# A change to a kernel

A Trainium2 kernel in raw Bass. Each change is traced through the code before it is run; then its result is given, and at the end why.

## The inputs

From the reference program:

~~~python
kernel_name = 'mk_gnn_resnorm_d4_gnn_r32_96f92c'
~~~

The reference program's inputs, by name, type and shape:

~~~text
x: float32 [50000, 128]
src: int32 [25000]
dst: int32 [25000]
edge_attr_128: float32 [25000, 128]
L0_gnn_W: float32 [128, 128]
L0_gnn_b: float32 [128]
L0_gnn_gamma: float32 [128]
L0_gnn_beta: float32 [128]
L1_gnn_weight: float32 [128, 128]
L1_gnn_bias: float32 [128]
L2_gnn_Wq: float32 [128, 128]
L2_gnn_bq: float32 [128]
L2_gnn_Wk: float32 [128, 128]
L2_gnn_bk: float32 [128]
L2_gnn_Wv: float32 [128, 128]
L2_gnn_bv: float32 [128]
L2_gnn_Wo: float32 [128, 128]
L2_gnn_bo: float32 [128]
L2_gnn_Wc: float32 [128, 8]
L2_gnn_bc: float32 [8]
L2_gnn_W1: float32 [128, 512]
L2_gnn_b1: float32 [512]
L2_gnn_W2: float32 [512, 128]
L2_gnn_b2: float32 [128]
L2_gnn_g1: float32 [128]
L2_gnn_be1: float32 [128]
L2_gnn_g2: float32 [128]
L2_gnn_be2: float32 [128]
L3_gnn_W: float32 [128, 128]
L3_gnn_b: float32 [128]
L3_gnn_alpha: float32 []
L3_gnn_gamma: float32 [128]
L3_gnn_beta: float32 [128]
~~~

## The kernel

This version passes the check below. Parts that the changes do not touch are left out, as marked.

~~~python
from contextlib import ExitStack
import concourse.bass as bass
from concourse import mybir
F32 = mybir.dt.float32
BF16 = mybir.dt.bfloat16
FP16 = mybir.dt.float16
I32 = mybir.dt.int32
ALU = mybir.AluOpType
ACT = mybir.ActivationFunctionType
AX = mybir.AxisListType
P = 128
D = 128
N = 50000
E = 25000
NH = 8
HD = D // NH
T = 200
EP = T * P
SC = 4
RE = P - 2
ET = T * RE
TB = 100
GT = 4
EG = T // GT
NJ = 8
NG = N // (P * NJ)
# ... lines 27 to 32 left out
def after(n, k=1):
# ... lines 34 to 39 left out
    def sb(self, stack, name, shape, dt=F32):
        return stack.enter_context(self.nc.sbuf_tensor(name, shape, dt))
# ... lines 42 to 48 left out
        def _(pool):
            for s in sems:
                pool.sem_clear(s)
# ... lines 52 to 54 left out
def ids_phase(k):
    nc = k.nc
    with ExitStack() as st:
        rows = k.sb(st, "ids_rows_i", [TB, 2, 2, P], I32)
# ... lines 59 to 69 left out
        stored = k.sem(st, "ids_stored")
# ... lines 71 to 110 left out
            def _(pe):
                pe.wait_ge(step, 3)
                for a in range(2):
                    for b in range(2):
                        nc.tensor.transpose(pt[:, a, 0, b * TB:(b + 1) * TB], rows_f[:, a, b, :], k.ident[0:TB, 0:TB])
                        last = nc.tensor.transpose(pt[:, a, 1, b * TB:(b + 1) * TB], low_f[:, a, b, :],
                                                   k.ident[0:TB, 0:TB])
                last.then_inc(turned, 1)
# ... lines 119 to 123 left out
        it = k.sb(st, "cst_iota", [P, P], I32)
# ... lines 125 to 130 left out
            def _(pool):
                nc.gpsimd.iota(it[:, :], pattern=[[1, P]], base=0, channel_multiplier=0).then_inc(made, 1)
                nc.gpsimd.iota(ih[:, :], pattern=[[1, NCOL]], base=0, channel_multiplier=0).then_inc(made, 1)
                nc.gpsimd.iota(ip[:, :], pattern=[[0, 1]], base=0, channel_multiplier=1).then_inc(made, 1)
# ... lines 135 to 158 left out
def count_phase(k):
    nc = k.nc
    with ExitStack() as st:
# ... lines 162 to 171 left out
        low_made = k.sem(st, "cnt_low_made")
# ... lines 173 to 176 left out
        filled = k.sem(st, "cnt_filled")
# ... lines 178 to 180 left out
            def _(sp):
                for table in (k.agg, k.x3):
                    fill(k, sp, table, k.zeros[:, :].rearrange("p (j d) -> p j d", j=NJ), filled)
                sp.wait_ge(filled, 32 * (NG + 1))
# ... lines 185 to 223 left out
            def _(act):
                act.wait_ge(step, 3)
                nc.scalar.activation(root[:, :], k.degree[:, :], ACT.Sqrt).then_inc(rooted, 1)
# ... lines 227 to 244 left out
def paced(eng, k, sem, value):
    eng.wait_ge(sem, value)
    eng.sem_inc(k.paces, 1)
LS = 5
US = 3
def rank_and_sum_phase(k, order, rows):
    nc = k.nc
    with ExitStack() as st:
# ... lines 253 to 261 left out
        eid = k.sb(st, "rank_eid", [P, T], I32)
# ... lines 263 to 265 left out
        sums = k.sb(st, "rank_sums", [P, US, GT, D])
        table = k.ps(st, "rank_table", [P, 512])
# ... lines 268 to 274 stand in the diff
        in0, out0 = list(k.gather_base), list(k.scatter_base)
        for g in range(EG):
            k.gather_base[g % SC] += 16 * GT
        for g in range(EG):
            k.scatter_base[g % US] += 16 * GT
        def landed(g):
            return in0[g % SC] + g // SC * 16 * GT + 16 * GT
        def stored(g):
            return out0[g % US] + g // US * 16 * GT + 16 * GT
        with nc.Block() as block:
            @block.sync
            def _(sp):
                def load_src(g):
                    if g >= 2:
                        sp.wait_ge(s["twinned"], (g - 1) * GT)
                    sp.dma_start(src_b[:, g % 2, :], k.src_row[g * (GT * P):(g + 1) * (GT * P)].partition_broadcast(P))\
                      .then_inc(s[f"src_ready{g % 2}"], 16)
                def load_dst(g):
                    if g >= 2:
                        sp.wait_ge(s["masked"], g - 1)
# ... lines 295 to 301 stand in the diff
                def gather(g):
                    if g >= SC:
                        pool.wait_ge(k.gathered[g % SC], landed(g - SC))
                    for t in range(g * GT, (g + 1) * GT):
                        nc.gpsimd.indirect_dma_start(
                            out=rows[:, t, :], out_offset=None, in_=k.x,
                            in_offset=bass.IndirectOffsetOnAxis(ap=k.node_idx[:, 0, t:t + 1], axis=0))\
                            .then_inc(k.gathered[g % SC], 16)
                def scatter(g):
                    pool.wait_ge(s["copied"], (g + 1) * GT)
                    for j in range(GT):
                        t = g * GT + j
                        nc.gpsimd.indirect_dma_start(
                            out=k.agg, out_offset=bass.IndirectOffsetOnAxis(ap=order.last_idx[:, t:t + 1], axis=0),
                            in_=sums[:, g % US, j, :], in_offset=None, bounds_check=N - 1, oob_is_err=False)\
                            .then_inc(k.scattered[g % US], 16)
# ... lines 318 to 321 left out
            def _(dve):
# ... lines 323 to 326 left out
                    nc.vector.tensor_copy(load4[:, :, a], k.id_col[:, 0, a, :]).then_inc(s["filled"], 1)
# ... lines 328 to 362 left out
                def masks(n):
# ... lines 364 to 369 left out
                    own, prev = (c[:, g * GT:g * GT + GT].unsqueeze(2).broadcast_to([P, GT, P])
# ... lines 371 to 446 left out
def order_phase(k, order, tag):
    nc = k.nc
    sorted_ = order.payload is not None
    with ExitStack() as st:
# ... lines 451 to 458 left out
        with nc.Block() as block:
            @block.sync
            def _(sp):
                if sorted_:
                    sp.dma_start(row4[:, :, :, :], order.payload.rearrange("(b r e) c -> r b e c", b=2, e=P))\
                      .then_inc(s["loaded"], 16)
                    sp.wait_ge(s["step"], 4)
                    sp.dma_start(order.id_row[0:EP].rearrange("(b r e) -> r b e", b=2, e=P), row3[:, :, 0, :])\
                      .then_inc(s["stored"], 16)
                    sp.dma_start(order.id_row[EP:EP + 1].rearrange("(r e) -> r e", r=1), minus[:, :])\
                      .then_inc(s["stored"], 16)
                    sp.wait_ge(s["stored"], 32)
                sp.dma_start(nxt[:, :, :], order.id_row[1:EP + 1].rearrange("(b r e) -> r b e", b=2, e=P))\
                  .then_inc(s["shifted"], 16)
                sp.wait_ge(s["shifted"], 16)
            @block.vector
            def _(dve):
                at = 0
                if sorted_:
# ... lines 478 to 487 left out
                    at = 9
# ... lines 489 to 505 left out
            def _(pe):
                if sorted_:
                    pe.wait_ge(s["step"], 4)
                    for c in range(3):
                        for b in range(2):
                            last = nc.tensor.transpose(pt[:, c, b * TB:(b + 1) * TB], row3[:, b, c, :],
                                                       k.ident[0:TB, 0:TB])
                    last.then_inc(s["turned"], 1)
                else:
                    pe.sem_inc(s["turned"], 1)
                pe.wait_ge(s["shifted"], 16)
                for b in range(2):
                    last = nc.tensor.transpose(pt[:, 3, b * TB:(b + 1) * TB], nxt[:, b, :], k.ident[0:TB, 0:TB])
                last.then_inc(s["turned"], 1)
        clear_semaphores(nc, list(s.values()))
SS = 3
def segment_sum_phase(k, order, table, width, index, dest, tag, weigh, project=None, bias=None,
# ... lines 523 to 525 left out
    with ExitStack() as st:
        rows = k.sb(st, tag + "_rows", [P, SS, GT, width])
# ... lines 528 to 530 left out
        vals = k.sb(st, tag + "_vals", [P, 2, GT, D]) if weigh else None
# ... lines 532 to 543 left out
        got, put = k.gathered, k.scattered
        in0, out0 = list(k.gather_base), list(k.scatter_base)
        if linear:
            got = [s[f"rows_in{u}"] for u in range(SS)]
# ... lines 548 to 552 left out
        def landed(g):
            if linear:
                return (g // SS + 1) * 16
            return in0[g % SS] + (g // SS + 1) * 16 * GT
        def stored(g):
            return out0[g % SS] + (g // SS + 1) * 16 * GT
# ... lines 559 to 561 left out
        with nc.Block() as block:
            @block.sync
            def _(sp):
                def load(g):
# ... lines 566 to 612 left out
            def _(dve):
                def masks(g):
# ... lines 615 to 618 left out
                    own, prev = (c[:, g * GT:g * GT + GT].unsqueeze(2).broadcast_to([P, GT, P])
# ... lines 620 to 661 left out
            def _(pe):
                def sum_up(g):
# ... lines 664 to 669 left out
                    for j in range(GT):
# ... lines 671 to 673 left out
                        own = vals[:, u, j, :] if weigh else rows[:, g % SS, j, :]
# ... lines 675 to 687 left out
                def product(g):
# ... lines 689 to 738 left out
def node_rows(table, n, p, width=D):
    at = slice(n * P * NJ, n * P * NJ + p * NJ) if isinstance(n, int) else bass.ds(n * (P * NJ), P * NJ)
    return table[at, :].rearrange("(p j) d -> p j d", p=p)
def tail(n):
    return P if n < NG else TAILP
class Linear:
    def __init__(self, k, st, tag, weight, bias=None, cols=NJ, out=None, spare=None):
# ... lines 746 to 751 left out
        self.copied = k.sem(st, tag + "_copied")
# ... lines 753 to 768 left out
    def product(self, pe, n, p):
# ... lines 770 to 781 left out
class Norm:
    STEPS = 4
    def __init__(self, k, st, tag, cols=NJ, eps=EPS, factor=1.0, slots=2, floor=None):
# ... lines 785 to 791 left out
        self.scaled = k.sem(st, tag + "_scaled")
# ... lines 793 to 835 left out
    def negate(self, dve, n, u, p):
        self.invert(dve, n, u, p)
        self.k.nc.vector.scalar_tensor_tensor(self.shift[0:p, u, :], self.mean[0:p, u, :], -1.0,
                                              self.scale[0:p, u, :], ALU.mult, ALU.mult).then_inc(self.shifted, 1)
# ... lines 840 to 846 left out
def moments_phase(k):
    nc = k.nc
    with ExitStack() as st:
# ... lines 850 to 869 left out
        def nth(n):
            return 16 * (n // YS + 1)
        with nc.Block() as block:
            @block.sync
            def _(sp):
                def load(n):
# ... lines 876 to 878 left out
                    sp.dma_start(x[0:p, u, :, :], node_rows(k.x, n, p)).then_inc(s[f"x_in{u}"], 16)
                    if n >= YS:
                        sp.wait_ge(s["made"], n - YS + 1)
                    sp.dma_start(agg[0:p, u, :, :], node_rows(k.agg, n, p)).then_inc(s[f"agg_in{u}"], 16)
                def store(n):
                    u, p = n % YS, tail(n)
                    sp.wait_ge(s["made"], n + 1)
                    sp.dma_start(node_rows(k.y, n, p), y[0:p, u, :, 0:D]).then_inc(s[f"stored{u}"], 16)
                load(0)
                sp.dma_start(w[:, :], k.a["L0_gnn_W"]).then_inc(s["wloaded"], 16)
                sp.dma_start(gb[:, 0, :], k.a["L0_gnn_gamma"].partition_broadcast(P)).then_inc(s["wloaded"], 16)
                sp.dma_start(gb[:, 1, :], k.a["L0_gnn_beta"].partition_broadcast(P)).then_inc(s["wloaded"], 16)
# ... lines 891 to 896 stand in the diff
                def make(n):
                    u, p = n % YS, tail(n)
                    dve.wait_ge(s["owned"], n + 1)
                    dve.wait_ge(s[f"agg_in{u}"], nth(n))
# ... lines 901 to 906 left out
                dve.wait_ge(s["summed"], 1)
# ... lines 908 to 930 left out
            def _(act):
                def own(n):
# ... lines 933 to 960 left out
                pe.sem_inc(s["summed"], 1)
# ... lines 962 to 972 left out
def load_constants(k, names):
    nc = k.nc
    with ExitStack() as st:
        got = k.sem(st, "const_got")
        with nc.Block() as block:
            @block.sync
            def _(sp):
                for dst, src in names:
                    sp.dma_start(dst, src).then_inc(got, 16)
                sp.wait_ge(got, 16 * len(names))
        clear_semaphores(nc, [got])
def split_biases(k, st, tag, biases, parts=None):
# ... lines 985 to 988 left out
    with ExitStack() as inner:
        step = k.sem(inner, tag + "_step")
        work = k.sb(inner, tag + "_work", [3, 5, D])
        half = k.sb(inner, tag + "_half", [3, 3, D], BF16)
# ... lines 993 to 1016 left out
CS = 4
def send_payloads(k, pool):
    def sent(g):
        return k.scatter_base[RF + g % 2] + g // 2 * 16 * GT + 16 * GT
    for g in range(EG):
        if g >= 2:
            pool.wait_ge(k.scattered[RF + g % 2], sent(g - 2))
        for t in range(g * GT, (g + 1) * GT):
            k.nc.gpsimd.indirect_dma_start(
                out=k.sorted4[:, :], out_offset=bass.IndirectOffsetOnAxis(ap=k.rank[:, t:t + 1], axis=0),
# ... lines 1027 to 1033 stand in the diff
        b1 = k.sb(st, "cap_b1", [3, D])
        load_constants(k, [(w1[:, :], k.a["L1_gnn_weight"]), (b1[:, :], k.a["L1_gnn_bias"].partition_broadcast(3))])
        gcn_b, caps_b = split_biases(k, st, "cap_bias", [k.gcn_c[0:3, :], b1[:, :]])
        x, y, u1, x1, cap = (k.sb(st, "cap_" + t, [P, CS, NJ, D]) for t in ("in", "y", "u", "x1", "cap"))
        square = k.sb(st, "cap_square", [P, 2, NJ, D])
        length = k.sb(st, "cap_length", [P, CS, 3, NJ * NH])
        conv_t, caps_t = (k.sb(st, f"cap_{t}_t", [P, 2, NJ, P]) for t in ("conv", "caps"))
# ... lines 1041 to 1050 stand in the diff
            @block.sync
            def _(sp):
                def load(n):
                    u, p = n % CS, tail(n)
                    if n >= CS:
                        sp.wait_ge(s["conv_turned"], n - CS + 1)
                    sp.dma_start(y[0:p, u, :, :], node_rows(k.y, n, p)).then_inc(s[f"y_in{u}"], 16)
                    if n >= CS:
                        sp.wait_ge(s["added"], n - CS + 1)
                    sp.dma_start(x[0:p, u, :, :], node_rows(k.x, n, p)).then_inc(s[f"x_in{u}"], 16)
                def store_x1(n):
                    u, p = n % CS, tail(n)
                    sp.wait_ge(s["normed"], n + 1)
                    sp.dma_start(node_rows(k.layer1, n, p, 2 * D)[:, :, 0:D], x1[0:p, u, :, :])\
                      .then_inc(s[f"x1_stored{u}"], 16)
                def store_cap(n):
                    u, p = n % CS, tail(n)
# ... lines 1068 to 1083 stand in the diff
                    nc.vector.tensor_reduce(length[0:p, u, 0, :],
                                            square[0:p, n % 2, :, :].rearrange("p j (h d) -> p (j h) d", h=NH), AX.X,
                                            ALU.add).then_inc(s["reduced"], 1)
                def scale(n):
                    u, p = n % CS, tail(n)
# ... lines 1089 to 1091 left out
                    for b in range(2):
                        half = cap[0:p, u, 4 * b:4 * b + 4, :].rearrange("p j (h d) -> p j h d", h=NH)
# ... lines 1094 to 1096 left out
                    ins.then_inc(s["scaled"], 1)
                def add(n):
                    u, p = n % CS, tail(n)
                    dve.wait_ge(s["conv_made"], n + 1)
# ... lines 1101 to 1108 left out
                def bend(n):
                    u, p = n % CS, tail(n)
                    dve.wait_ge(s["leaked"], n + 1)
                    for b in range(2):
                        half = cap[0:p, u, 4 * b:4 * b + 4, :]
# ... lines 1114 to 1159 left out
            def _(pe):
# ... lines 1161 to 1176 left out
                def product(what, freed, turned, weight, bias, out):
# ... lines 1178 to 1199 left out
        self.own, self.far, self.last = (k.sb(st, "w_" + x, [P, T], I32) for x in ("own", "far", "last"))
def wide_order_phase(k, wide):
    nc = k.nc
    with ExitStack() as st:
# ... lines 1204 to 1210 left out
        real = k.sb(st, "wo_real", [P, 1])
# ... lines 1212 to 1221 left out
            def _(sp):
                for rows, first in ((row4, 0), (next4, 1)):
                    sp.dma_start(rows[:, :, :, :], k.sorted4[first:first + ET, :]
                                 .rearrange("(b r e) c -> r b e c", b=2, e=RE)).then_inc(s["loaded"], 16)
# ... lines 1226 to 1241 left out
                v.tensor_copy(row3[:, :, 2, 0:RE], next4[:, :, :, 0]).then_inc(s["rows"], 1)
# ... lines 1243 to 1294 left out
RT = 2 * GT
RU = T // RT
RF = 3
def pipeline(units, *stages):
    for m in range(units + max(lag for _, lag in stages)):
        for stage, lag in stages:
            if 0 <= m - lag < units:
                stage(m - lag)
def routing_phase(k, wide, steps):
    nc = k.nc
    with ExitStack() as st:
        def sb(name, shape, dt=F32):
            return k.sb(st, "ro_" + name, shape, dt)
        mask = sb("mask", [P, RF, RT, RE])
        far = sb("far", [P, RF, RT, D])
# ... lines 1310 to 1315 left out
        end_out = sb("end_out", [2, RT, D])
        part = sb("part", [TB, 2, 2, D])
        total = sb("total", [TB, 2, 2, D])
        acc = [k.ps(st, f"ro_acc{u}", [P, RT, D]) for u in range(2)]
        end_ps = k.ps(st, "ro_end", [P, RT, D])
        total_ps = k.ps(st, "ro_total_ps", [P, 2, 2, D])
# ... lines 1322 to 1336 stand in the diff
        own, sent = y, far
        real = slice(0, RE)
        def by_head(ap):
            return ap.rearrange("p t (h d) -> p t h d", h=NH)
        def per_head(ap, p=P):
            return ap.rearrange("p (t h) -> p t h", h=NH).unsqueeze(3).broadcast_to([p, RT, NH, HD])
        def flat(ap):
            return ap.rearrange("p t d -> p (t d)")
        def nth(n):
            return n // RF * 16 + 16
# ... lines 1347 to 1354 left out
        with nc.Block() as block:
            @block.sync
            def _(sp):
                def put_ends(step):
                    def stage(n):
                        sp.wait_ge(s["end_copied"], step * RU + n + 1)
                        for lo, hi in end_pieces(n):
                            for a in range(2):
                                sp.dma_start(part[lo % TB:lo % TB + hi - lo, a, lo // TB, :],
                                             end_out[a:a + 1, lo - tile(n, 0):hi - tile(n, 0), :])\
                                  .then_inc(s["part_put"], 16)
                    return stage
                def load_row(n):
                    u = n % RF
                    if n >= RF:
                        sp.wait_ge(s[f"mask_kept{u}"], nth(n - RF))
# ... lines 1371 to 1376 stand in the diff
                    sp.dma_start(k.masks[n], flat(mask[:, u, :, :])).then_inc(s[f"mask_kept{u}"], 16)
# ... lines 1378 to 1384 stand in the diff
                def load(step):
                    def load_masks(n):
                        g, u = (step - 1) * RU + n, ((step - 1) * RU + n) % RF
                        if g >= RF:
                            sp.wait_ge(s["summed"], g - RF + 1)
                        sp.dma_start(flat(mask[:, u, :, :]), k.masks[n]).then_inc(s[f"mask_in{u}"], 16)
                    def load_pairs(n):
                        g, u = (step - 1) * RU + n, ((step - 1) * RU + n) % RF
                        if g >= RF:
                            sp.wait_ge(s["dotted"], RU + g - RF + 1)
                        sp.dma_start(flat(far[:, u, :, :]), k.far[n]).then_inc(s[f"far_in{u}"], 16)
                        if g >= RF:
                            sp.wait_ge(s["valued"], RU + g - RF + 1)
                        sp.dma_start(flat(both[:, u, :, :]), k.both[n]).then_inc(s[f"both_in{u}"], 16)
                    return load_masks, load_pairs
                def hand(step):
                    sp.wait_ge(s["total_copied"], step + 1)
                    for a in range(2):
                        for b in range(2):
                            sp.dma_start(k.vals[RE + a:RE + a + 1, b * TB:(b + 1) * TB, :], total[:, a, b, :])\
                              .then_inc(s["handed_put"], 16)
                for step in range(1, steps + 1):
# ... lines 1407 to 1414 left out
                    if step < steps:
                        pairs(0)
                        pipeline(RU, (lambda n: masks(n + RF) if n + RF < RU else None, 0),
                                 (lambda n: pairs(n + 1) if n + 1 < RU else None, 0), (put_ends(step), 3))
                    else:
                        pipeline(RU - RF, (lambda n: masks(n + RF), 0))
            @block.gpsimd
# ... lines 1422 to 1439 stand in the diff
                        g, u = (step - 1) * RU + n, ((step - 1) * RU + n) % RF
                        pool.wait_ge(s[f"both_in{u}"], nth(g))
                        pool.wait_ge(s["weighed"], RU + g + 1)
                        pool.wait_ge(s["summed"], g + 1)
                        nc.gpsimd.tensor_tensor(by_head(k.vals[real, n * RT:(n + 1) * RT, :]),
                                                by_head(both[real, u, :, :]), per_head(weight[real, n % 2, :], RE),
# ... lines 1446 to 1449 left out
                def scatter(n):
                    u = n % RF
                    pool.wait_ge(s["sent"], n + 1)
                    for j in range(RT):
                        t = tile(n, j)
                        nc.gpsimd.indirect_dma_start(
                            out=k.layer1_halves, out_offset=bass.IndirectOffsetOnAxis(ap=wide.last[real, t:t + 1], axis=0),
                            in_=sent[real, u, j, :], in_offset=None, bounds_check=2 * N - 1, oob_is_err=False)\
                            .then_inc(s[f"put{u}"], 16)
                pipeline(RU, (scatter, 0))
                for u in range(RF):
                    pool.wait_ge(s[f"put{u}"], k.scatter_base[u])
            @block.vector
            def _(dve):
                v = nc.vector
                v.memset(far[:, :, :, :], 0.0).then_inc(s["blank"], 1)
# ... lines 1466 to 1472 stand in the diff
                    if n >= 1:
                        dve.wait_ge(s["dotted"], n)
                    v.tensor_tensor(terms[:, :, :], far[:, u, :, :], own[:, w, :, :], ALU.mult).then_inc(s["product"], 1)
                    dve.wait_ge(s[f"rows{w}"], n // 2 * 16 + 16)
                    ids = wide.id_col[:, n * RT:(n + 1) * RT].unsqueeze(2).broadcast_to([P, RT, RE])
                    v.tensor_tensor(mask[:, u, :, :], mask[:, u, :, :], ids, ALU.is_equal).then_inc(s["mask_made"], 1)
                    dve.wait_ge(s["product"], n + 1)
                    if n >= 2:
                        dve.wait_ge(s["weighed"], n - 1)
                    v.tensor_reduce(dots[:, w, :], terms[:, :, :].rearrange("p t (h d) -> p (t h) d", h=NH), AX.X,
                                    ALU.add).then_inc(s["dotted"], 1)
# ... lines 1484 to 1642 left out
CE = CT * P
Q = NH * CH
# ... lines 1645 to 1667 left out
            def _(dve):
                v = nc.vector
                c = Chain(dve, s["step"], 4)
                c.begin(0)
                dve.wait_ge(s["made"], 1)
                c.link(v.tensor_tensor(b[:, :, :], ps[0:3, 0:3 * D].rearrange("p (i d) -> p i d", i=3),
                                       b[:, :, :], ALU.add))
                c.link(v.tensor_scalar(k.qkv_w[:, :, :], w[:, :, :], g1[:, 0:1], None, ALU.mult))
                c.link(v.tensor_scalar(k.qkv_w[:, 0, :], k.qkv_w[:, 0, :], HD ** -0.5, None, ALU.mult))
                c.link(v.tensor_scalar(b[:, 0, :], b[:, 0, :], HD ** -0.5, None, ALU.mult))
                c.end()
            @block.tensor
            def _(pe):
                nc.tensor.matmul(ps[0:3, 0:3 * D], be1[:, :], w[:, :, :].rearrange("p i d -> p (i d)"), start=True,
                                 stop=True).then_inc(s["made"], 1)
# ... lines 1683 to 1685 left out
def scores_phase(k, o):
    nc = k.nc
    C = 2 * GT
    with ExitStack() as st:
        rows = k.sb(st, "sc_rows", [P, SC, C, 2 * D])
# ... lines 1691 to 1713 left out
        with nc.Block() as block:
            @block.sync
            def _(sp):
                edge_attr = k.a["edge_attr_128"]
                def load(g, i, u, p):
                    sp.wait_ge(s["attr_free"], g + 1)
                    if not isinstance(g, int) or g < full:
                        at = slice(g * (GT * P), (g + 1) * (GT * P)) if isinstance(g, int) else bass.ds(g * (GT * P), GT * P)
                        sp.dma_start(attr[:, u, :, :], edge_attr[at, :].rearrange("(t p) d -> p t d", p=P))\
                          .then_inc(s[f"attr{u}"], 16)
                    elif g == full:
                        at, left = full * GT * P, E - full * GT * P
# ... lines 1726 to 1732 left out
                def put(g, i, u, p):
                    sp.wait_ge(s["value"], g + 2)
                    at = slice(g * (GT * P), (g + 1) * (GT * P)) if isinstance(g, int) else bass.ds(g * (GT * P), GT * P)
                    sp.dma_start(k.values[at, 0:D].rearrange("(t p) d -> p t d", p=P), value[:, u, :, :])\
                      .then_inc(s[f"value_put{u}"], 16)
# ... lines 1738 to 1744 left out
            def _(pool):
                for g in range(EG):
                    if g >= SC:
                        pool.wait_ge(s["added"], g - SC + 1)
                    for c in range(2):
                        for j in range(GT):
                            t = g * GT + j
                            nc.gpsimd.indirect_dma_start(
                                out=rows[:, g % SC, c * GT + j, :], out_offset=None, in_=k.layer1,
                                in_offset=bass.IndirectOffsetOnAxis(ap=k.node_idx[:, c, t:t + 1], axis=0))\
                                .then_inc(k.gathered[g % SC], 16)
# ... lines 1756 to 1797 left out
                act.sem_inc(s["copied"], 1)
# ... lines 1799 to 1837 left out
        def sb(name, shape, dt=F32):
            return k.sb(st, "sm_" + name, shape, dt)
# ... lines 1840 to 1842 left out
        keep = sb("keep", [Q, 2, CE])
# ... lines 1844 to 1888 left out
                    v.tensor_copy(score[:, kt * P:(kt + 1) * P], t_ps[0:Q, kt % 4, :]).then_inc(s["copied"], 1)
# ... lines 1890 to 1967 left out
            def _(act):
                for j in range(NJ):
                    act.dma_start(bo_rows[:, j, :], k.a["L2_gnn_bo"].partition_broadcast(P)).then_inc(s["bo_loaded"], 16)
                act.wait_ge(s["bo_loaded"], 16 * NJ)
                fill(k, act, k.msum, bo_rows, s["msum_filled"])
                act.wait_ge(s["step"], softmax_phase.shifted)
                nc.scalar.activation(p[:, :], score[:, :], ACT.Exp).then_inc(s["exp"], 1)
# ... lines 1975 to 2001 left out
        def sb(name, shape):
            return k.sb(st, "si_" + name, shape)
# ... lines 2004 to 2016 left out
        s, sp, u = self.s, self.k.nc.sync, n % 2
# ... lines 2018 to 2024 left out
        s, sp, u = self.s, self.k.nc.sync, n % 2
# ... lines 2026 to 2048 left out
    def negate(self, n):
        if n <= NG:
            self.norm.negate(self.k.nc.vector, n, n % 2, tail(n))
# ... lines 2052 to 2083 left out
        def sb(name, shape):
            return k.sb(st, "tf_" + name, shape)
# ... lines 2086 to 2092 left out
        last_id = sb("last_id", [1, EG])
        unit = k.sb(st, "tf_unit", [1, 2, EG], I32)
# ... lines 2095 to 2110 left out
        in0, out0 = list(k.gather_base), list(k.scatter_base)
# ... lines 2112 to 2114 left out
        def fetched(g):
            return in0[g % XS] + g // XS * 16 * GT + 16 * GT
        def sent(g):
            return out0[g % RF] + g // RF * 16 * GT + 16 * GT
        def nth(n):
            return n // TL * 16 + 16
# ... lines 2121 to 2135 left out
                def landed(n):
                    sp.wait_ge(s[f"stored{n % 2}"], n // 2 * 16 + 16)
                    sp.sem_inc(s["landed"], 1)
# ... lines 2139 to 2144 left out
                def fetch(g):
                    if g >= XS:
                        pool.wait_ge(k.scattered[(g - XS) % RF], sent(g - XS))
                    blocks = pool.value_load(unit[0:1, 1, g:g + 1], min_val=1, max_val=NG + 1)
                    paced(pool, k, s["landed"], blocks)
                    for j in range(GT):
                        t = g * GT + j
                        nc.gpsimd.indirect_dma_start(
                            out=edge_x[:, g % XS, j, :], out_offset=None, in_=k.x3,
                            in_offset=bass.IndirectOffsetOnAxis(ap=src_idx[:, t:t + 1], axis=0))\
                            .then_inc(k.gathered[g % XS], 16)
# ... lines 2156 to 2172 left out
                v.tensor_copy(unit[:, 0, :], last_id[:, :]).then_inc(s["unit_step"], 1)
                dve.wait_ge(s["unit_step"], 1)
                v.tensor_scalar(unit[:, 1, :], unit[:, 0, :], 10, None, ALU.arith_shift_right).then_inc(s["unit_step"], 1)
                dve.wait_ge(s["unit_step"], 2)
                v.tensor_scalar(unit[:, 1, :], unit[:, 1, :], 1, NG + 1, ALU.add, ALU.min).then_inc(s["indexed"], 1)
# ... lines 2178 to 2274 left out
class OwnPart:
# ... lines 2276 to 2278 left out
        def sb(name, shape):
            return k.sb(st, "op_" + name, shape)
        self.w, self.w_t, self.bias, self.beta = sb("w", [P, D]), sb("w_t", [P, D]), sb("bias", [P, D]), sb("beta", [P, D])
        self.gamma, self.mix, self.floor = sb("gamma", [P, D]), sb("mix", [P, 4]), sb("floor", [P, NCOL])
        self.x3, self.part, self.own, self.shifted = (sb(x, [P, 2, NJ, D]) for x in ("x3", "part", "own", "shifted"))
# ... lines 2284 to 2308 left out
                def _(act):
                    nc.scalar.activation(mix[:, 1:2], mix[:, 0:1], ACT.Exp, scale=-1.0).then_inc(s["w_exp"], 1)
                @block.tensor
                def _(pe):
                    nc.tensor.transpose(w_ps[:, 0:D], self.w[:, :], k.ident[:, :]).then_inc(s["w_turned"], 1)
# ... lines 2314 to 2325 left out
    def load(self, n):
        s, sp, u = self.s, self.k.nc.sync, n % 2
# ... lines 2328 to 2335 left out
        s, sp, u = self.s, self.k.nc.sync, n % 2
# ... lines 2337 to 2349 left out
    def mix_in(self, n):
# ... lines 2351 to 2353 left out
        def wide(row):
# ... lines 2355 to 2393 left out
    def product(self, n):
        if n <= NG:
            self.conv.product(self.k.nc.tensor, n, tail(n))
ML = 3
def mean_layer_phase(k, own_part, out):
    nc = k.nc
    with ExitStack() as st:
        def sb(name, shape):
            return k.sb(st, "ml_" + name, shape)
        agg, own, shifted = (sb(x, [P, ML, NJ, D]) for x in ("agg", "own", "shifted"))
        z, scaled, total, res = (sb(x, [P, 2, NJ, D]) for x in ("z", "scaled", "total", "res"))
# ... lines 2405 to 2409 left out
        def nth(n):
            return n // ML * 16 + 16
        with nc.Block() as block:
            @block.sync
            def _(sp):
                def load(tile, table, what, free):
                    def stage(n):
# ... lines 2417 to 2419 left out
                        sp.dma_start(tile[0:p, u, :, :], node_rows(table, n, p)).then_inc(s[f"{what}_in{u}"], 16)
                    return stage
                def store(n):
                    sp.wait_ge(s["res_made"], n + 1)
                    sp.dma_start(node_rows(out, n, tail(n)), res[0:tail(n), n % 2, :, :]).then_inc(s[f"stored{n % 2}"], 16)
                pipeline(NG + 1, (load(agg, k.agg, "agg", conv.turned), 0), (load(own, k.own, "own", s["z_made"]), 0),
# ... lines 2426 to 2440 stand in the diff
                for norm in norms:
                    norm.prepare(dve)
                dve.sem_inc(conv.free, 1)
                def gather_up(n):
                    u, q, p = n % 2, n % ML, tail(n)
                    dve.wait_ge(s[f"own_in{q}"], nth(n))
                    dve.wait_ge(conv.made, n + 2)
                    if n >= 2:
                        dve.wait_ge(s["normed"], n - 1)
                    for b in range(2):
                        ins = v.tensor_tensor(z[0:p, u, 4 * b:4 * b + 4, :], own[0:p, q, 4 * b:4 * b + 4, :],
                                              conv.out[b][0:p, :, :], ALU.add)
                    ins.then_inc(s["z_made"], 1)
# ... lines 2454 to 2459 stand in the diff
                    dve.wait_ge(s["gained"], n + 1)
                    if n >= 2:
                        dve.wait_ge(s["res_made"], n - 1)
                    v.tensor_tensor(total[0:p, u, :, :], scaled[0:p, u, :, :], shifted[0:p, q, :, :],
                                    ALU.add).then_inc(s["added"], 1)
                    dve.wait_ge(s["added"], n + 1)
# ... lines 2466 to 2472 stand in the diff
                def normalise(n):
                    u, p = n % 2, tail(n)
                    if n >= 2:
                        act.wait_ge(s["added"], n - 1)
                    norms[0].normalise_on_act(act, n, u, p, scaled[:, u, :, :], z[:, u, :, :]).then_inc(s["normed"], 1)
                def finish(n):
                    u, p = n % 2, tail(n)
                    if n >= 2:
                        act.wait_ge(s[f"stored{u}"], n // 2 * 16)
# ... lines 2482 to 2487 left out
            def _(pe):
                pe.sem_inc(conv.made, 1)
                def turn(n):
                    pe.wait_ge(s[f"agg_in{n % ML}"], nth(n))
                    conv.turn(pe, n, tail(n), agg[:, n % ML, :, :])
                pipeline(NG + 1, (turn, 0), (lambda n: conv.product(pe, n, tail(n)), 0))
        clear_semaphores(nc, [x for norm in norms for x in norm.sems] + conv.sems + list(s.values()))
ROUTING_STEPS = 4
def build(nc, a, out):
# ... lines 2497 to 2499 left out
    with ExitStack() as st:
        k.paces = k.sem(st, "paces")
        k.gather_base, k.scatter_base = [0] * SC, [0] * (RF + 2)
        k.gathered = [k.sem(st, f"gathered{u}") for u in range(SC)]
        k.scattered = [k.sem(st, f"scattered{u}") for u in range(RF + 2)]
        k.src_row = nc.dram_tensor("src_row", (EP + 1,), F32, kind="Internal").ap()
        k.dst_row = nc.dram_tensor("dst_row", (EP + 1,), F32, kind="Internal").ap()
        k.sorted4 = nc.dram_tensor("sorted4", (EP, 4), I32, kind="Internal").ap()
        k.sorted_row = nc.dram_tensor("sorted_row", (EP + 1,), F32, kind="Internal").ap()
        k.agg = nc.dram_tensor("agg", (N, D), F32, kind="Internal").ap()
# ... lines 2510 to 2515 stand in the diff
        k.msum = nc.dram_tensor("msum", (N, D), F32, kind="Internal").ap()
        k.edge_rows = nc.dram_tensor("edge_rows", (EP, D), F32, kind="Internal").ap()
        k.y = nc.dram_tensor("y", (N, D), F32, kind="Internal").ap()
        k.x3 = nc.dram_tensor("x3", (N, D), F32, kind="Internal").ap()
        k.own = nc.dram_tensor("own", (N, D), F32, kind="Internal").ap()
        k.shifted = nc.dram_tensor("shifted", (N, D), F32, kind="Internal").ap()
# ... lines 2522 to 2530 left out
        k.zeros = k.sb(st, "zeros", [P, NJ * D])
# ... lines 2532 to 2539 left out
        k.before = k.sb(st, "before", [P, P])
# ... lines 2541 to 2554 left out
        by_src = Order(k.sorted_row, k.sb(st, "s_id", [P, T]), k.sb(st, "s_prev", [P, T]),
                       k.sb(st, "s_last", [P, T], I32), k.sorted4, k.sb(st, "s_eid", [P, T], I32))
        constants_phase(k)
        ids_phase(k)
        with ExitStack() as filling:
            x_src = k.sb(filling, "x_src", [P, T, D])
            order_phase(k, by_dst, "ord_d")
# ... lines 2562 to 2575 stand in the diff
        scores_phase(k, by_dst)
        softmax_phase(k, by_dst)
        def by_head(dve, out, rows, g):
            return nc.vector.tensor_tensor(
                out.rearrange("p t (h d) -> p t h d", h=NH), rows[:, :, 0:D].rearrange("p t (h d) -> p t h d", h=NH),
                rows[:, :, D:D + NH].unsqueeze(3).broadcast_to([P, GT, NH, HD]), ALU.mult)
# ... lines 2582 to 2586 left out
        own_part = OwnPart(k, st)
# ... lines 2588 to 2609 left out
~~~

## The check

Each version is built for the chip and then run in the instruction-level simulator with its race detector on. The run must end, and the outputs must be finite and agree with the reference within bounds. A version can fail by a data race, a semaphore race, a deadlock, NaN or inf, wrong values, a read of memory that it has not written, or a refusal by the build. The simulator fills memory that was never written with NaN and refuses most reads of bytes that still belong to an earlier tile.

## Change 1, to the kernel above

~~~diff
--- before.py
+++ after.py
@@ -268,7 +268,7 @@
         look = [k.ps(st, f"rank_look{b}", [P, 2, 512]) for b in range(2)]
         turned = k.ps(st, "rank_turned", [P, 4, P])
         acc = [k.ps(st, f"rank_acc{b}", [P, 512]) for b in range(2)]
-        names = ["numbered", "filled", "src_ready0", "src_ready1", "dst_ready0", "dst_ready1", "low_made", "high_made",
+        names = ["numbered", "blanked", "filled", "src_ready0", "src_ready1", "dst_ready0", "dst_ready1", "low_made", "high_made",
                  "twinned", "turned", "low_copied", "table_copied", "added", "looked", "rank_picked", "dinv_picked",
                  "ranked", "weighed", "masked", "summed", "copied"]
         s = {x: k.sem(st, "rank_" + x) for x in names}
@@ -295,7 +295,13 @@
                     sp.dma_start(dst_b[:, g % 2, :, :].rearrange("p t e -> p (t e)"),
                                  order.id_row[g * (GT * P):(g + 1) * (GT * P)].partition_broadcast(P))\
                       .then_inc(s[f"dst_ready{g % 2}"], 16)
-                pipeline(EG, (load_src, 0), (load_dst, 0))
+                def blank(g):
+                    p = tail(g)
+                    for half in range(2):
+                        sp.dma_start(node_rows(k.layer1, g, p, 2 * D)[:, :, half * D:(half + 1) * D],
+                                     k.zeros[0:p, :].rearrange("p (j d) -> p j d", j=NJ)).then_inc(s["blanked"], 16)
+                pipeline(EG, (load_src, 0), (load_dst, 0), (lambda g: g <= NG and blank(g), 0))
+                sp.wait_ge(s["blanked"], 32 * (NG + 1))
             @block.gpsimd
             def _(pool):
                 nc.gpsimd.iota(eid[:, :], pattern=[[P, T]], base=0, channel_multiplier=1).then_inc(s["numbered"], 1)
@@ -891,6 +897,9 @@
                 pipeline(NG + 1, (lambda n: n and load(n), 0), (store, YS - 1))
                 for n in range(NG + 1 - YS, NG + 1):
                     sp.wait_ge(s[f"stored{n % YS}"], nth(n))
+            @block.gpsimd
+            def _(pool):
+                send_payloads(k, pool)
             @block.vector
             def _(dve):
                 nc.vector.memset(y[:, :, :, D:D + 1], 1.0).then_inc(s["begun"], 1)
@@ -1027,7 +1036,9 @@
                 in_=k.payload[:, t, :], in_offset=None).then_inc(k.scattered[RF + g % 2], 16)
     for g in range(EG - 2, EG):
         pool.wait_ge(k.scattered[RF + g % 2], sent(g))
-def capsules_phase(k):
+    for g in range(EG):
+        k.scatter_base[RF + g % 2] += 16 * GT
+def capsules_phase(k, wide):
     nc = k.nc
     with ExitStack() as st:
         w1 = k.sb(st, "cap_w1", [P, D])
@@ -1041,10 +1052,21 @@
         norm = Norm(k, st, "cap_norm", eps=EPS / 4, slots=CS)
         conv_tps, conv_out, caps_tps, caps_out = ([k.ps(st, f"cap_{t}{b}", [P, 4, P]) for b in range(2)]
                                                   for t in ("conv_tps", "conv_out", "caps_tps", "caps_out"))
-        names = ["conv_turned", "conv_copied", "conv_made", "added", "normed", "caps_turned", "caps_copied", "caps_made",
+        last_id = k.sb(st, "cap_last_id", [1, EG], I32)
+        unit = k.sb(st, "cap_unit", [1, 2, EG], I32)
+        own = k.sb(st, "cap_own", [P, SC, GT, D])
+        names = ["last_in", "unit_step", "indexed", "landed", "conv_turned", "conv_copied", "conv_made", "added", "normed", "caps_turned", "caps_copied", "caps_made",
                  "leaked", "bent", "squared", "reduced", "sized", "inverted", "scaled"]
         names += [f"{t}{u}" for t in ("x_in", "y_in", "x1_stored", "cap_stored") for u in range(CS)]
         s = {t: k.sem(st, "cap_" + t) for t in names}
+        in0, out0 = list(k.gather_base), list(k.scatter_base)
+        for g in range(EG):
+            k.gather_base[g % SC] += 16 * GT
+            k.scatter_base[g % SC] += 16
+        def fetched(g):
+            return in0[g % SC] + g // SC * 16 * GT + 16 * GT
+        def stored(g):
+            return out0[g % SC] + g // SC * 16 + 16
         def nth(n):
             return 16 * (n // CS + 1)
         with nc.Block() as block:
@@ -1068,16 +1090,47 @@
                     sp.wait_ge(s["scaled"], n + 1)
                     sp.dma_start(node_rows(k.layer1, n, p, 2 * D)[:, :, D:2 * D], cap[0:p, u, :, :])\
                       .then_inc(s[f"cap_stored{u}"], 16)
-                pipeline(NG + 1, (store_cap, 9), (store_x1, 5), (load, 0))
+                def landed(n):
+                    sp.wait_ge(s[f"cap_stored{n % CS}"], nth(n))
+                    sp.sem_inc(s["landed"], 1)
+                sp.dma_start(last_id[:, :], k.sorted4[0:ET, :].rearrange("(r g e) c -> r g e c", r=1, e=GT * RE)
+                             [:, :, GT * RE - 1, 0], allow_slow_non_contiguous=True).then_inc(s["last_in"], 16)
+                pipeline(NG + 1, (store_cap, 9), (store_x1, 5), (load, 0), (landed, 10))
                 for n in range(NG + 1 - CS, NG + 1):
                     sp.wait_ge(s[f"x1_stored{n % CS}"], nth(n))
                     sp.wait_ge(s[f"cap_stored{n % CS}"], nth(n))
             @block.gpsimd
             def _(pool):
-                send_payloads(k, pool)
+                pool.wait_ge(s["indexed"], 1)
+                def fetch(g):
+                    blocks = pool.value_load(unit[0:1, 1, g:g + 1], min_val=1, max_val=NG + 1)
+                    paced(pool, k, s["landed"], blocks)
+                    if g >= SC:
+                        pool.wait_ge(k.scattered[g % SC], stored(g - SC))
+                    for j in range(GT):
+                        t = g * GT + j
+                        nc.gpsimd.indirect_dma_start(
+                            out=own[0:RE, g % SC, j, :], out_offset=None, in_=k.layer1_halves,
+                            in_offset=bass.IndirectOffsetOnAxis(ap=wide.own[0:RE, t:t + 1], axis=0))\
+                            .then_inc(k.gathered[g % SC], 16)
+                def put(g):
+                    pool.wait_ge(k.gathered[g % SC], fetched(g))
+                    at = g % (RT // GT) * GT * D
+                    nc.gpsimd.dma_start(k.own_rows[g // (RT // GT), :, at:at + GT * D],
+                                        own[0:RE, g % SC, :, :].rearrange("p t d -> p (t d)"))\
+                        .then_inc(k.scattered[g % SC], 16)
+                pipeline(EG, (fetch, 0), (put, 2))
+                for g in range(EG - SC, EG):
+                    pool.wait_ge(k.scattered[g % SC], stored(g))
             @block.vector
             def _(dve):
                 norm.prepare(dve)
+                dve.wait_ge(s["last_in"], 16)
+                nc.vector.tensor_scalar(unit[:, 0, :], last_id[:, :], 10, None, ALU.arith_shift_right)\
+                    .then_inc(s["unit_step"], 1)
+                dve.wait_ge(s["unit_step"], 1)
+                nc.vector.tensor_scalar(unit[:, 1, :], unit[:, 0, :], 1, NG + 1, ALU.add, ALU.min)\
+                    .then_inc(s["indexed"], 1)
                 def reduce(n):
                     u, p = n % CS, tail(n)
                     dve.wait_ge(s["squared"], n + 1)
@@ -1322,15 +1375,15 @@
         names = (["blank", "rows0", "rows1", "paired", "product", "weighed", "valued", "mask_made", "mask_kept0",
                   "mask_kept1", "mask_kept2", "far_kept0", "far_kept1", "far_kept2", "both_kept0", "both_kept1",
                   "both_kept2", "end_made", "end_copied", "part_put", "totalled",
-                  "total_copied", "handed_put", "summed", "copied", "squared", "dotted", "lengthed", "log",
+                  "total_copied", "handed_put", "own_in0", "own_in1", "summed", "copied", "squared", "dotted", "lengthed", "log",
                   "inverse", "scored", "sent"]
                  + [f"{x}_in{u}" for x in ("mask", "far", "both") for u in range(RF)])
         s = {x: k.sem(st, "ro_" + x) for x in names}
         sems = list(s.values())
         in0, out0 = list(k.gather_base), list(k.scatter_base)
-        for u in range(2):
+        for u in range(RF):
             s[f"got{u}"] = k.gathered[u]
-            k.gather_base[u] += (RU + 1 - u) // 2 * 32 * RT
+            k.gather_base[u] += (RU + RF - 1 - u) // RF * 16 * RT
         for u in range(RF):
             s[f"put{u}"] = k.scattered[u]
             k.scatter_base[u] += (RU + RF - 1 - u) // RF * 16 * RT
@@ -1371,6 +1424,12 @@
                     sp.dma_start(flat(mask[:, u, :, :]),
                                  k.sorted_row[n * RT * RE:(n + 1) * RT * RE].partition_broadcast(P))\
                       .then_inc(s[f"rows{n % 2}"], 16)
+                def load_own(n):
+                    if n < 2:
+                        sp.wait_ge(s["blank"], 2)
+                    else:
+                        sp.wait_ge(s["product"], n - 1)
+                    sp.dma_start(flat(own[real, n % 2, :, :]), k.own_rows[n]).then_inc(s[f"own_in{n % 2}"], 16)
                 def keep(n):
                     u = n % RF
                     sp.wait_ge(s["mask_made"], n + 1)
@@ -1378,7 +1437,7 @@
                     sp.wait_ge(s["paired"], n + 1)
                     sp.dma_start(k.far[n], flat(far[:, u, :, :])).then_inc(s[f"far_kept{u}"], 16)
                     sp.dma_start(k.both[n], flat(both[:, u, :, :])).then_inc(s[f"both_kept{u}"], 16)
-                pipeline(RU, (load_row, 0), (keep, 1), (put_ends(0), 1))
+                pipeline(RU, (load_own, 0), (load_row, 0), (keep, 1), (put_ends(0), 1))
                 for what in ("mask", "far", "both"):
                     for u in range(RF):
                         sp.wait_ge(s[f"{what}_kept{u}"], nth(RU - 1 - (RU - 1 - u) % RF))
@@ -1422,18 +1481,17 @@
             def _(pool):
                 def gather(n):
                     u = n % RF
-                    pool.wait_ge(s["blank"], 2)
-                    if n >= 2:
-                        pool.wait_ge(s["product"], n - 1)
+                    pool.wait_ge(s["blank"], 1)
+                    if n >= RF:
+                        pool.wait_ge(s["product"], n - RF + 1)
                     if n >= RF:
                         pool.wait_ge(s[f"far_kept{u}"], nth(n - RF))
                     for j in range(RT):
                         t = tile(n, j)
-                        for rows, column in ((far[real, u, j, :], wide.far), (own[real, n % 2, j, :], wide.own)):
-                            nc.gpsimd.indirect_dma_start(
-                                out=rows, out_offset=None, in_=k.layer1_halves,
-                                in_offset=bass.IndirectOffsetOnAxis(ap=column[real, t:t + 1], axis=0))\
-                                .then_inc(s[f"got{n % 2}"], 16)
+                        nc.gpsimd.indirect_dma_start(
+                            out=far[real, u, j, :], out_offset=None, in_=k.layer1_halves,
+                            in_offset=bass.IndirectOffsetOnAxis(ap=wide.far[real, t:t + 1], axis=0))\
+                            .then_inc(s[f"got{u}"], 16)
                 pipeline(RU, (gather, 0))
                 def values(step):
                     def stage(n):
@@ -1466,7 +1524,8 @@
                 v.memset(own[:, :, :, :], 0.0).then_inc(s["blank"], 1)
                 def first_scores(n):
                     u, w = n % RF, n % 2
-                    dve.wait_ge(s[f"got{w}"], in0[w] + (n // 2 + 1) * 32 * RT)
+                    dve.wait_ge(s[f"got{u}"], in0[u] + (n // RF + 1) * 16 * RT)
+                    dve.wait_ge(s[f"own_in{w}"], n // 2 * 16 + 16)
                     if n >= RF:
                         dve.wait_ge(s[f"both_kept{u}"], nth(n - RF))
                     v.tensor_tensor(both[:, u, :, :], far[:, u, :, :], own[:, w, :, :], ALU.add).then_inc(s["paired"], 1)
@@ -2426,15 +2485,6 @@
                          (load(shifted, k.shifted, "shifted", s["added"]), 2), (store, 5))
                 sp.wait_ge(s["stored0"], 16 * (NG // 2 + 1))
                 sp.wait_ge(s["stored1"], 16 * (NG // 2))
-            @block.gpsimd
-            def _(pool):
-                def gain(n):
-                    u, p = n % 2, tail(n)
-                    pool.wait_ge(s["normed"], n + 1)
-                    nc.gpsimd.tensor_tensor(scaled[0:p, u, :, :], scaled[0:p, u, :, :],
-                                            own_part.gamma[0:p, :].unsqueeze(1).broadcast_to([p, NJ, D]),
-                                            ALU.mult).then_inc(s["gained"], 1)
-                pipeline(NG + 1, (gain, 0))
             @block.vector
             def _(dve):
                 v = nc.vector
@@ -2454,6 +2504,12 @@
                     dve.wait_ge(s["z_made"], n + 1)
                     dve.sem_inc(conv.free, 1)
                     norms[0].statistics(dve, n, u, p, z[:, u, :, :])
+                def gain(n):
+                    u, p = n % 2, tail(n)
+                    dve.wait_ge(s["normed"], n + 1)
+                    v.tensor_tensor(scaled[0:p, u, :, :], scaled[0:p, u, :, :],
+                                    own_part.gamma[0:p, :].unsqueeze(1).broadcast_to([p, NJ, D]),
+                                    ALU.mult).then_inc(s["gained"], 1)
                 def add(n):
                     u, q, p = n % 2, n % ML, tail(n)
                     dve.wait_ge(s[f"shifted_in{q}"], nth(n))
@@ -2466,7 +2522,7 @@
                     norms[1].statistics(dve, n, u, p, total[:, u, :, :])
                 def negate(m):
                     return lambda n: norms[m].negate(dve, n, n % 2, tail(n))
-                pipeline(NG + 1, (negate(0), 2), (negate(1), 4), (gather_up, 1), (add, 3))
+                pipeline(NG + 1, (negate(0), 2), (negate(1), 4), (gain, 3), (gather_up, 1), (add, 3))
             @block.scalar
             def _(act):
                 act.sem_inc(conv.copied, 1)
@@ -2510,6 +2566,7 @@
         k.layer1 = nc.dram_tensor("layer1", (N, 2 * D), F32, kind="Internal").ap()
         k.layer1_halves = k.layer1.rearrange("n (c d) -> (n c) d", c=2)
         k.masks = nc.dram_tensor("masks", (RU, P, RT * RE), F32, kind="Internal").ap()
+        k.own_rows = nc.dram_tensor("own_rows", (RU, RE, RT * D), F32, kind="Internal").ap()
         k.far = nc.dram_tensor("far", (RU, P, RT * D), F32, kind="Internal").ap()
         k.both = nc.dram_tensor("both", (RU, P, RT * D), F32, kind="Internal").ap()
         k.values = nc.dram_tensor("values", (EP, D + NH), F32, kind="Internal").ap()
@@ -2562,14 +2619,14 @@
             count_phase(k)
             rank_and_sum_phase(k, by_dst, x_src)
         moments_phase(k)
-        capsules_phase(k)
         order_phase(k, by_src, "ord_s")
         with ExitStack() as routing:
-            k.vals = k.sb(routing, "vals", [P, T, D])
             k.end_mask = k.sb(routing, "end_mask", [P, T, 2])
             k.handed = k.sb(routing, "handed", [TB, 2, 2, T])
             wide = Wide(k, routing)
             wide_order_phase(k, wide)
+            capsules_phase(k, wide)
+            k.vals = k.sb(routing, "vals", [P, T, D])
             routing_phase(k, wide, ROUTING_STEPS)
         k.scores = k.sb(st, "scores", [P, T, NH])
         attention_weights_phase(k, st)
~~~

### Trace

1. Hunks in order.
 - `rank_and_sum_phase`: new semaphore `blanked`; SP fills both halves of `k.layer1` with `k.zeros`.
 - `moments_phase`: Pool now runs `send_payloads`.
 - `send_payloads`: advances `k.scatter_base[RF..RF+1]`.
 - `capsules_phase`: takes `wide`; adds `last_id`, `unit`, `own` and four semaphores; SP counts `landed`; Pool gathers own rows and writes them to `k.own_rows`; DVE computes block counts.
 - `routing_phase`: `own_in0/1`, SP `load_own`; Pool gathers only `far`, on three `got` semaphores.
 - `mean_layer_phase`: `gain` moves from Pool to DVE.
 - `build`: new DRAM `own_rows`; `capsules_phase` runs after `wide_order_phase`; `k.vals` is allocated after it.

2. Blank fill. `pipeline(EG, ...)` runs g = 0..49, and `g <= NG and blank(g)` stops at 48, since NG = 50000 // 1024 = 48. The last block holds 848 rows, 106 partitions of 8. Each g issues two DMAs, so the total is 49 * 2 * 16 = 32 * 49, which equals the closing `wait_ge(s["blanked"], 32 * (NG + 1))`. Source `[p, 8, 128]` matches destination `[p, 8, 128]`. `k.zeros` was already read by the fill in `count_phase`. Nothing in this phase reads `layer1`, and the phase waits for the full count before later phases write it.

3. `send_payloads` in moments. Are rank and payload ready? `rank_and_sum_phase` precedes moments, and the function formerly ran in the phase right after moments. Its loop over the last two groups waits `sent(48)` and `sent(49)`, so `sorted4` has landed before `order_phase(k, by_src, ...)` reads it. The base is advanced after all `sent` calls. Each parity sees 25 groups, 25 * 64 = 1600 in both bases. This matters because capsules now uses `k.scattered[3]`, which is `RF + 0`; its `out0[3]` therefore includes 1600. Some of the writers of `payload` are left out.

4. Capsules counts. For g = 0..49, gathered[g % 4] gains 4 * 16 = 64 and `fetched(g)` is `in0 + g//4*64 + 64`. Scattered gains 16, and `stored(g)` is `out0 + g//4*16 + 16`. Trip m = 0: fetch(0). m = 4: fetch(4) waits stored(0), whose put was issued at m = 2. m = 49: fetch(49) waits stored(45); then put(47). m = 50, 51: put(48), put(49). The ending loop waits groups 46..49. Reuse of a gathered semaphore at g + 4 follows stored(g), which follows fetched(g), so no wait can be met by a later group's partial counts, the hazard the Trainium skill's DMA page describes for two DMAs sharing one semaphore.

5. Can a gather read a capsule row before it is stored? SP runs `landed(n)` at lag 10, after `store_cap(n)` at lag 9. It waits `cap_stored{n%4} >= 16*(n//4+1)`, a full count; the next store on that slot is n + 4, issued later. So `landed >= b` means blocks 0..b-1 are complete in the capsule half. The group's last sorted id is at `GT * RE - 1` = 503 of each 504; 25200 / 504 = 50 groups. Block count is `(id >> 10) + 1`, capped at 49; for id 1023 it is 1, for 1024 it is 2. With ascending ids, all of the group lies in landed blocks.

6. Suspicion: `landed` ignores `x1_stored`. If `wide.own` named the x1 half, the gather would read rows whose own store semaphore `landed` does not wait for. The lines forming `own` are left out. The routing scatter overwrites rows of `layer1_halves`, while scores still reads the pair as `[x1 | capsules]`, and routing works per head on these rows; everything printed fits the capsule half, so x1 is not read. It remains the most delicate assumption.

7. `last_id` and `unit`. `sorted4` is I32 and `last_id` is I32 `[1, 50]`; the DMA's full 16 is awaited by DVE. The shift result is waited through `unit_step` before the add/min, as the Trainium skill's Vector page demands for same-engine read after write. Pool waits `indexed` before `value_load`. Column 0 as key agrees with `next4[:, :, :, 0]`, used as the next id. No DVE wait here depends on Pool, and SP issues the load before its pipeline, so no cycle arises.

8. Addresses. put(g) writes `own_rows[g // 2, :, (g%2)*512 : +512]`; RU = 25, RT * D = 1024, RE = 126. g = 0 covers tiles 0..3 of unit 0, g = 1 tiles 4..7, g = 49 the second half of unit 24. Every byte of `own_rows` is written before routing reads it. `own[0:RE]` is all that put reads.

9. Routing counts. `got{u}` has (25 + 2 - u)//3 units: 9, 8, 8, each 8 * 16 = 128, equal to `16 * RT`. DVE waits `in0[u] + (n//3+1)*128`. Gather n reuses slot n-3 after `product >= n-2`, the count reached by unit n-3, and after `far_kept(n-3)`; both add and product of n-3 lie before that product increment on DVE. `blank >= 1` suffices for far, because the far memset increments first.

10. `load_own(n)`: n = 0, 1 wait both blanks; n = 2 waits product 1, unit 0. n = 24 waits product 23, unit 22, the previous user of slot 0. `own_in{w}` reaches `n//2*16+16`. Could SP block? At iteration m it waits for unit m-2's product, but `keep(m-2)` in the previous iteration already waited `mask_made >= m-1`, which follows that product. Own m is issued before keep(m-1), so DVE always has its input. Partitions 126, 127 stay zero from the memset.

11. `gain` on DVE. In iteration m it waits `normed >= m-2`. The following `gather_up(m-1)` already waits `normed >= (m-1)-1` = m-2, and `add(m-3)` needs it too. Thus no new wait is introduced from m = 3 on; in the drain, add alone has the same dependency. normalise(n) waits `added >= n-1`, add(n-2), issued earlier. Operands are SBUF, both from partition 0; add still waits `gained`. The sole removed producer of `gained` is replaced.

12. Build order and space. `wide` exists before capsules. Allocating `vals` (100 KiB) after `capsules_phase` keeps it from lying beside the new 8 KiB `own`; the capsule tiles shown total about 116 KiB. Whether left-out lines of `wide_order_phase` name `k.vals` cannot be seen; printed uses are only in routing. The scatter base read at routing's end is taken after capsules advanced it.

13. Weighing: all printed counts, slots and orders close. The riskiest new access is the paced gather from `layer1_halves` while stores continue, closed by `sp.wait_ge(s[f"cap_stored{n % CS}"], nth(n))` before `landed`. Remaining doubt lies in the hidden definition of `wide.own` and hidden uses of `k.vals`. The forecast is a pass.

Verdict before the run: it passes the check (chance of passing: 83 in 100).

### Result

The version passed the check. It also gave the right result on a Trainium2 chip.

## Why change 1 passed

A near version failed with a semaphore race:

~~~text
SemaphoreRace: DVE (I-3413) waits for semaphore $130 rank_filled >= 2, which can be met by DVE (I-3410) (incremented it to 1), DVE (I-3411) (incremented it to 2) and also by SP (I-1810) (incremented it to 18): on hardware the wait may pass after either.
~~~

From that version to this one (the hunks that bear on the fault; 7 others are left out):

~~~diff
--- before.py
+++ after.py
@@ -269,5 +269,5 @@
         turned = k.ps(st, "rank_turned", [P, 4, P])
         acc = [k.ps(st, f"rank_acc{b}", [P, 512]) for b in range(2)]
-        names = ["numbered", "filled", "src_ready0", "src_ready1", "dst_ready0", "dst_ready1", "low_made", "high_made",
+        names = ["numbered", "blanked", "filled", "src_ready0", "src_ready1", "dst_ready0", "dst_ready1", "low_made", "high_made",
                  "twinned", "turned", "low_copied", "table_copied", "added", "looked", "rank_picked", "dinv_picked",
                  "ranked", "weighed", "masked", "summed", "copied"]
@@ -300,7 +300,7 @@
                     for half in range(2):
                         sp.dma_start(node_rows(k.layer1, g, p, 2 * D)[:, :, half * D:(half + 1) * D],
-                                     k.zeros[0:p, :].rearrange("p (j d) -> p j d", j=NJ)).then_inc(s["filled"], 16)
+                                     k.zeros[0:p, :].rearrange("p (j d) -> p j d", j=NJ)).then_inc(s["blanked"], 16)
                 pipeline(EG, (load_src, 0), (load_dst, 0), (lambda g: g <= NG and blank(g), 0))
-                sp.wait_ge(s["filled"], 32 * (NG + 1))
+                sp.wait_ge(s["blanked"], 32 * (NG + 1))
             @block.gpsimd
             def _(pool):
~~~

The place where it could most easily have broken is the new fill of `k.layer1` on SP in `rank_and_sum_phase`, which runs beside DVE work in the same block. What keeps it right is that each fill DMA ends in `.then_inc(s["blanked"], 16)`, a name added to `names` for this purpose, and SP alone waits for `32 * (NG + 1)` on it.

The near version put those increments on `s["filled"]`. DVE already counts its own copies there by one: `nc.vector.tensor_copy(load4[:, :, a], ...).then_inc(s["filled"], 1)`. The message names the result: DVE I-3413 waits for `rank_filled >= 2`, which DVE I-3410 and I-3411 meet, but SP I-1810 can also meet it by raising the count to 18. The wait then proves nothing about the two copies that fill `load4`. The rule, that a wait must not be satisfiable by an increment it did not count, unless that increment is ordered after the wait or after the increments the wait counted, comes from the check and the message. The DMA page warns of the same arithmetic for two DMAs sharing one semaphore.

No chip run of the near version is shown; an early pass could let DVE go on before its copies completed. The version shown passed the check and gave the right result on a Trainium2 chip.

The trace in hindsight. The forecast was right. Step 2 recounted the `blanked` total, 32 * 49, and that closes SP's own wait, but it did not ask whether the fill shares a semaphore with the DVE waits of its block, which is where the near version broke. Step 13 instead named the paced gather as the riskiest access; its line holds too. Step 6 rested on the left-out definition of `wide.own`, step 12 on unseen uses of `k.vals`, and step 3 left the writers of `payload` open. The pass settles these for the check's inputs, and the chip result agrees.

To carry over. When a change adds DMAs on one queue to a block, check that the semaphore they increment is not one another engine waits on for its own, smaller increments, unless the DMAs' increments are ordered after that wait or after the increments it counts.
